# A change to a kernel

A Trainium2 kernel in raw Bass. Each change is traced through the code before it is run; then its result is given, and at the end why.

## The inputs

The reference program's inputs, by name, type and shape:

~~~text
x: float32 [64, 64, 256]
cond_64: float32 [64, 64]
fside_16xSxS_0: float32 [16, 64, 64]
mask_BxS_bf1: bool [64, 64]
mask_BxS_bk0: bool [64, 64]
L0_cond_g_norm: float32 [256]
L0_cond_Wq: float32 [256, 1024]
L0_cond_Wkv: float32 [256, 128]
L0_cond_q_scale: float32 [64]
L0_cond_k_scale: float32 [64]
L0_cond_null_attn_bias: float32 [16]
L0_cond_w0: float32 [1, 256]
L0_cond_b0: float32 [256]
L0_cond_g0: float32 [256]
L0_cond_w1: float32 [256, 256]
L0_cond_b1: float32 [256]
L0_cond_g1: float32 [256]
L0_cond_w2: float32 [256, 16]
L0_cond_b2: float32 [16]
L0_cond_Wout: float32 [1024, 256]
L0_cond_g_out: float32 [256]
L0_ffn_W_fc: float32 [1024, 256]
L0_ffn_W_proj: float32 [256, 1024]
L1_cond_g_in: float32 [256]
L1_cond_null_attn_bias: float32 [16]
L1_cond_Wq: float32 [256, 1024]
L1_cond_Wkv: float32 [256, 128]
L1_cond_Wo: float32 [1024, 256]
L1_cond_g_out: float32 [256]
L1_ffn_g1: float32 [256]
L1_ffn_g2: float32 [256]
L1_ffn_Wq: float32 [256, 256]
L1_ffn_Wkc: float32 [64, 256]
L1_ffn_Wvc: float32 [64, 256]
L1_ffn_Wo: float32 [256, 256]
L1_ffn_Wr: float32 [8, 256]
L1_ffn_expert_bias: float32 [8]
L1_ffn_sW1: float32 [256, 256]
L1_ffn_sW2: float32 [256, 256]
L1_ffn_sW3: float32 [256, 256]
L1_ffn_eW1: float32 [8, 256, 256]
L1_ffn_eW2: float32 [8, 256, 256]
L1_ffn_eW3: float32 [8, 256, 256]
~~~

## The kernel

This version passes the check below. Parts that the changes do not touch are left out, as marked.

~~~python
from contextlib import ExitStack
import concourse.bass as bass
import numpy as np
from concourse import mybir
F32 = mybir.dt.float32
F32R = mybir.dt.float32r
BF16 = mybir.dt.bfloat16
U8 = mybir.dt.uint8
I32 = mybir.dt.int32
ALU = mybir.AluOpType
ACT = mybir.ActivationFunctionType
AX = mybir.AxisListType
P = 128
SEQS, S, D = 64, 64, 256
TILES = SEQS * S // P
KD = D // P
H, DH = 16, 64
INNER = H * DH
CH = INNER // P
# ... lines 20 to 35 left out
E = 8
EP = E + 1
TOP_K = 2
ROUTED = TOP_K * TILES + E
SHARED_SLOT = 1
FIRST = 3 * TILES // 4
# ... lines 42 to 54 stand in the diff
def spikes(y):
    one, mem, n = np.float32(1.0), np.float32(0.0), 0
# ... lines 57 to 67 left out
LEVELS = [least_with(n + 1) for n in range(LIF_STEPS)]
# ... lines 69 to 72 left out
def reach(eng, sem, n):
    if not isinstance(n, int) or n > 0:
        eng.wait_ge(sem, n)
# ... lines 76 to 81 left out
def pipeline(eng, body, ahead, behind, between=None):
# ... lines 83 to 91 left out
        body(2 * pair + 1, 1)
    for i in range(last, TILES + behind):
# ... lines 94 to 100 stand in the diff
    for i in range(BEGUN, FIRST + 2 * BUFS):
        step(i, i % BUFS)
# ... lines 103 to 111 left out
def kind(t, what):
# ... lines 113 to 121 left out
def build(nc, a, out):
    ctx = ExitStack()
    with ctx:
        base = -(-nc.sbuf_base // 64) * 64
        place = {}
        def region(name, nbytes, at=None):
            nonlocal base
            if at is None:
                at, base = base, base + nbytes
            place[name] = [at, at + nbytes]
            return at
        def sb(where, name, shape, dt):
            n = int(np.prod(shape[1:])) * (1 if dt == U8 else 2 if dt == BF16 else 4)
            at, end = place[where]
            place[where][0] = at + -(-n // 32) * 32
            assert place[where][0] <= end, (where, name, place[where][0] - end)
            return nc.alloc_sbuf_tensor_at(name, shape, dt, offset=at)
        K = 1024
# ... lines 140 to 152 left out
        X = sb("x", "X", [P, TILES, D], F32)
        O = sb("o", "O", [P, TILES, D], F32)
        sems = {}
        def sem(name):
            if name not in sems:
                sems[name] = ctx.enter_context(nc.semaphore(name))
            return sems[name]
# ... lines 160 to 163 left out
        psQ = ctx.enter_context(nc.psum_tensor("psQ", [P, 2, 512], F32))
        psS = ctx.enter_context(nc.psum_tensor("psS", [P, 2, 512], F32))
# ... lines 166 to 176 left out
        bias_t = sb("bias", "bias_t", [P, H, S], F32)
# ... lines 178 to 225 left out
        SS = 512 - G2 * CH
# ... lines 227 to 229 left out
        c0 = sb("ffn_work", "c0", [P, G4, D], F32)
        region("second_cT", 8 * K, at=place["stage"][0])
        cT = [[sb(where, f"cT{i}{j}", [P, KD, GT], F32R) for j in range(2)] for i, where in enumerate(("ffn_work", "second_cT"))]
# ... lines 233 to 239 stand in the diff
        fst6 = sb("ffn_work", "fst6", [P, G4, 6], F32)
        fmv = sb("ffn_work", "fmv", [P, G4, 2], F32)
        fve = sb("ffn_work", "fve", [P, G4], F32)
        frs = sb("ffn_work", "frs", [P, G4], F32)
# ... lines 244 to 247 left out
        g1col = sb("blk_w", "g1col", [P, KD], F32)
        g2col = sb("const", "g2col", [P, KD], F32)
# ... lines 250 to 280 left out
        W = nc.alloc_sbuf_tensor_at("W", [P, EP, 2, EW], F32R, offset=w_at)
        raw_w = nc.alloc_sbuf_tensor_at("raw_w", [P, EP, 2, EW], F32, offset=w_at)
# ... lines 283 to 285 left out
        logits = sb("const", "logits", [P, TILES, E], F32)
        iota8 = sb("const", "iota8", [P, E], F32)
        before_f = sb("const", "before_f", [P, P], F32)
        before = sb("const", "before", [P, P], BF16)
# ... lines 290 to 294 left out
        rt = [sb("route2", f"rt{i}", [P, TILES, E], F32) for i in range(4)]
        rc = [sb("route", f"rc{i}", [P, TILES], F32) for i in range(5)]
# ... lines 297 to 299 left out
        iota_tile = sb("route", "iota_tile", [P, ROUTED], F32)
        iota_row = sb("route", "iota_row", [P, P], F32)
        iota_part = sb("route", "iota_part", [P, 1], F32)
        number = sb("route", "number", [P, TOP_K * TILES], F32)
        pos = sb("route", "pos", [P, TOP_K, TILES], F32)
# ... lines 305 to 313 stand in the diff
        rows = sb("tile", "rows", [P, BUFS, D], F32)
        exT = [[sb("tile", f"exT{i}{j}", [P, KD, P], F32R) for j in range(2)] for i in range(2)]
# ... lines 316 to 318 left out
        region("result", 4 * K, at=place["bias"][0] - 4 * K)
        region("more_result", 4 * K, at=route_at)
        result = [sb("more_result" if i < 4 else "result", f"result{i}", [P, D], F32) for i in range(BUFS)]
        source = sb("const", "source", [P, ROUTED + BUFS], I32)
# ... lines 323 to 332 stand in the diff
        lo_kvn = attw + 4 * KD * (2 * INNER + KVN)
        lo_o = attw + 4 * KD * 2 * (INNER + KVN) + 4 * CH * D
        raw_q = nc.alloc_sbuf_tensor_at("raw_q", [P, KD, INNER], F32, offset=lo_q)
        raw_kvn = nc.alloc_sbuf_tensor_at("raw_kvn", [P, KD, KVN], F32, offset=lo_kvn)
        raw_o = nc.alloc_sbuf_tensor_at("raw_o", [P, CH, D], F32, offset=lo_o)
# ... lines 338 to 354 left out
        r_out = sb("relpos", "r_out", [H, P], F32)
        wn_tmp = sb("relpos", "wn_tmp", [P, H, DH], F32)
        rel_dram = nc.dram_tensor("rel_bias", (H, S, P), F32, kind="Internal").ap()
# ... lines 358 to 366 left out
        def nth(L, name, n):
            return n + COUNTS[name] if L["done"] else n
# ... lines 369 to 382 left out
        def _(sp):
            def load_layer(L):
                ld = sem("l_loaded")
# ... lines 386 to 388 left out
                for half in range(2):
                    sp.dma_start(nvcol[half * DH:(half + 1) * DH, :], a["null"][1:2, :].rearrange("o d -> d o"),
                                 allow_slow_non_contiguous=True).then_inc(ld, 16)
                for b in range(2):
                    sp.dma_start(nbias[b * S:(b + 1) * S, :], a[L["nb"]][b:b + 1, :].to_broadcast([S, H])).then_inc(ld, 16)
                for b in range(2):
                    seq = a[L["mask"]].rearrange("(t b) j -> b t j", b=2)[b:b + 1]
                    if L["cosine"]:
                        for half in range(2):
                            row = half * S + b * (S // 2)
                            sp.dma_start(mask_w[row:row + S // 2, :, :], seq.to_broadcast([S // 2, TILES, S // 4])).then_inc(ld, 16)
                    else:
                        sp.dma_start(mask_w[b * S:(b + 1) * S, :, :], seq.to_broadcast([S, TILES, S // 4])).then_inc(ld, 16)
                sp.dma_start(raw_q[:], a[L["wq"]].rearrange("(k p) n -> p k n", p=P)).then_inc(ld, 16)
                sp.dma_start(raw_kvn[:, :, 0:2 * DH], a[L["wkv"]].rearrange("(k p) n -> p k n", p=P)).then_inc(ld, 16)
                sp.dma_start(raw_o[:], a[L["wo"]].rearrange("(k p) n -> p k n", p=P)).then_inc(ld, 16)
            def load_ffn(t):
                if t == 2:
                    sp.dma_start(gout0[:], a["g_out0"].rearrange("(k p) -> p k", p=P), allow_slow_non_contiguous=True).then_inc(sem("f_loaded"), 16)
# ... lines 408 to 411 left out
            def load_block(t):
                if t != TILES - 2:
# ... lines 414 to 421 stand in the diff
                sp.dma_start(raw_bwo[:], a["Wo"].rearrange("(k p) n -> p k n", p=P)).then_inc(ld, 16)
                sp.dma_start(bwr[:], a["Wr"].rearrange("(k p) n -> p k n", p=P)).then_inc(ld, 16)
# ... lines 424 to 435 left out
            for half in range(2):
                for row, name in ((ksc, "k_scale"), (qsc, "q_scale")):
                    sp.dma_start(row[half * DH:(half + 1) * DH, :], a[name].rearrange("(d o) -> d o", o=1),
                                 allow_slow_non_contiguous=True).then_inc(sem("l_loaded"), 16)
            for row, name in ((ksrow, "k_scale"), (qsrow, "q_scale")):
                sp.dma_start(row[:], a[name].rearrange("(o d) -> o d", o=1).to_broadcast([P, DH])).then_inc(sem("l_loaded"), 16)
            for name, key in (("w0", "rw0"), ("b0", "rb0"), ("g0", "rg0"), ("b1", "rb1"), ("g1", "rg1")):
                sp.dma_start(r_rows[name][:], a[key].rearrange("(o d) -> o d", o=1).to_broadcast([P, D])).then_inc(sem("rel_loaded"), 16)
            sp.dma_start(r_w1[:], a["rw1"].rearrange("(k p) n -> p k n", p=P)).then_inc(sem("rel_loaded"), 16)
            sp.dma_start(r_w2[:], a["rw2"].rearrange("(k p) n -> p k n", p=P)).then_inc(sem("rel_loaded"), 16)
# ... lines 446 to 453 stand in the diff
                             bass.AP(rel_dram.tensor, (1 - half) * S * P + S - 1, [[P - 1, S], [2 * S * P, CH], [1, S]])).then_inc(sem("l_braw"), 16)
# ... lines 455 to 460 left out
            sp.dma_start(bias_t[0:S, :, :], a["fside"].rearrange("h i j -> i h j")).then_inc(sem("l_braw"), 16)
# ... lines 462 to 477 stand in the diff
                for half in range(2):
# ... lines 479 to 483 left out
            with sp.Fori(1, TILES // 2) as pair:
# ... lines 485 to 492 stand in the diff
                             xf_all[:, 8 * j:8 * j + 8, :]).then_inc(sem("xf_stored"), 16)
# ... lines 494 to 505 stand in the diff
                sp.dma_start(both[g][:].rearrange("p j k d -> p (j k d)"),
# ... lines 507 to 512 left out
        def _(pool):
# ... lines 514 to 549 left out
            def rel_rstd(k):
                pool.wait_ge(sem("rel_mv"), k + 1)
                nc.gpsimd.tensor_scalar(r_rs[:, 0:1], r_mv[:, 1:2], 1.0, 1e-5, ALU.mult, ALU.add).then_inc(sem("rel_rstd"), 1)
# ... lines 553 to 559 stand in the diff
                else:
                    pool.wait_ge(sem("f_lo"), FC * GROUPS)
                for half in range(2):
                    v = bias_t[half * S:(half + 1) * S, :, :]
                    nc.gpsimd.affine_select(out=v, in_=v, compare_op=ALU.is_ge, fill=NEG, base=0,
                                            pattern=[[0, H], [-1, S]], channel_multiplier=1).then_inc(sem("l_causal"), 1)
                pool.wait_ge(sem("l_causal"), nth(L, "causal", 2))
# ... lines 567 to 681 left out
            def store_result(r, m):
                apart(pool, (sem("e_idx"), r + 1),
                            (sem("e_out"), FIRST + r + 1))
# ... lines 685 to 693 stand in the diff
                fetch(r, r % BUFS)
            turns = (ROUTED - ahead) // BUFS
# ... lines 696 to 704 left out
        def _(act):
            def split_hi(L):
                n = L["n"]
                act.wait_ge(sem("l_loaded"), nth(L, "loaded", LOADED[n]))
                act.wait_ge(sem("l_wn"), nth(L, "wn", KD))
                for k in range(KD):
                    nc.scalar.activation(wkvn[0][:, k, :], raw_kvn[:, k, :], ACT.Copy, scale=gcol[:, k:k + 1]).then_inc(sem("l_whi"), 1)
# ... lines 712 to 721 left out
            def attention(L, between):
                done = L["done"]
                first_bank = QBANKS * PAIRS * (done // TILES)
                def query_bank(i, cc):
# ... lines 726 to 731 left out
                    ins = nc.scalar.activation(qT[g % 2][:, 2 * n:2 * n + 2, :].rearrange("p c q -> p (c q)"), psQ[:, cc, :], ACT.Copy)
                    if L["cosine"]:
                        reach(act, sem("t_ssm"), i + 1)
                        ins = nc.scalar.activation(sqT[cc][:].rearrange("p c q -> p (c q)"), psQ[:, cc, :], ACT.Square)
                    ins.then_inc(sem("t_qev"), 1)
                def step(i):
                    t = i - 1
                    if live(t):
# ... lines 740 to 742 left out
                        if L["cosine"] and t % G2 == 0:
                            act.wait_ge(sem("t_ssm"), i + 1)
                            reach(act, sem("t_qmx"), t // G2)
                            for half, bank in enumerate((psM, psW)):
                                ins = nc.scalar.activation(qss[:].rearrange("p j (c a) -> p j c a", a=2)[:, :, :, half],
# ... lines 748 to 786 left out
                    if live(t) and L["cosine"]:
                        act.wait_ge(sem("t_rk"), t + 1)
                        reach(act, sem("t_kTp"), t)
                        nc.scalar.activation(kn[:], kvs[:, 0:DH].unsqueeze(1).to_broadcast([P, 2, DH]), ACT.Copy,
                                             scale=rk[:, 0:1]).then_inc(sem("t_kn"), 1)
# ... lines 792 to 812 left out
            def second_layer(i):
# ... lines 814 to 823 left out
                elif i == TILES:
                    act.wait_ge(sem("f_loaded"), 48)
                    for k in range(KD):
                        nc.scalar.activation(wfc[0][:, k, :], raw_fc[:, k, :], ACT.Copy, scale=gout0[:, k:k + 1]).then_inc(sem("f_whi"), 1)
# ... lines 828 to 830 left out
            def ffn_in_hi(g, par):
                act.wait_ge(sem("f_cTp"), g + 1)
                reach(act, sem("f_up"), FC * (g - 1))
                nc.scalar.activation(cT[par][0][:], psT[:], ACT.Copy).then_inc(sem("f_chi"), 1)
# ... lines 835 to 838 left out
            def ffn_hi(s, par):
# ... lines 840 to 843 left out
                nc.scalar.activation(hT[par][0][:], hf[par][:], ACT.Copy).then_inc(sem("f_hi"), 1)
# ... lines 845 to 856 stand in the diff
                        split_q_hi(f - 3)
                    elif last and f == 5:
# ... lines 859 to 868 left out
                norm_hi(TILES, t)
# ... lines 870 to 876 stand in the diff
            attention(LAYERS[1], block_weights)
            act.wait_ge(sem("t_oev"), 2 * TILES)
            def block_step(i, par):
                t = i + 2
                if live(t):
# ... lines 882 to 884 left out
                    nc.scalar.activation(sqj[0][:], O[:, t, :], ACT.Square, scale=float(D) ** -0.5, accum_out=ss1[par][:]).then_inc(sem("d_ss1"), 1)
                t = i - 5
                if live(t):
                    act.wait_ge(sem("t_pv"), BLK + t + 1)
                    reach(act, sem("t_wo"), BLK + t)
                    nc.scalar.activation(boT[0][:], psM[:, 0:D].rearrange("p (k q) -> p k q", q=P), ACT.Copy).then_inc(sem("t_ohi"), 1)
# ... lines 891 to 908 left out
                if live(t):
# ... lines 910 to 912 left out
                    nc.scalar.activation(bkT[:], psT[:, 0, D:D + P], ACT.Copy, scale=float(DH) ** -0.5).then_inc(sem("t_kT"), 1)
                t = i - 1
                if live(t):
# ... lines 916 to 918 left out
                    nc.scalar.activation(bk[:], psQ[:, 1, D:D + DH].unsqueeze(1).to_broadcast([P, 2, DH]), ACT.Copy).then_inc(sem("t_kn"), 1)
                    nc.scalar.activation(v_all[:, t, :], psQ[:, 1, D + DH:QKV], ACT.Copy).then_inc(sem("t_vp"), 1)
                t = i
                if live(t):
                    act.wait_ge(sem("t_xTp"), BLK + t + 1)
                    reach(act, sem("t_qp"), 2 * BLK + t)
                    nc.scalar.activation(nxT[0][:], psQ[:, 0, 0:D].rearrange("p (k q) -> p k q", q=P), ACT.Copy).then_inc(sem("t_xhi"), 1)
                t = i - 6
                if live(t):
                    act.wait_ge(sem("d_X1"), t + 1)
# ... lines 929 to 946 stand in the diff
                t = i - 2
                if kind(t, shared):
# ... lines 949 to 952 left out
                if kind(t, shared):
                    act.wait_ge(sem("e_xTp"), t + 1)
                    reach(act, sem("e_up"), t - 1)
                    nc.scalar.activation(exT[par][0][:], psT[:, 1, 0:D].rearrange("p (k q) -> p k q", q=P), ACT.Copy).then_inc(sem("e_xhi"), 1)
                t = i - 4
                if kind(t, shared) == "routed":
# ... lines 959 to 961 left out
                    nc.scalar.activation(result[n][:], psW[:, 0:D], ACT.Copy).then_inc(sem("e_out"), 1)
                t = i - 3
                if kind(t, shared):
                    act.wait_ge(sem("e_hTp"), t + 1)
                    reach(act, sem("e_dn"), t)
# ... lines 967 to 984 stand in the diff
                if i >= TILES:
                    first_half(i - MERGE)
            pipeline(act, block_step, 4, BEHIND, merged)
            def scale_results(g):
                act.wait_ge(*read_back(g))
                for k in ((0, 1) if g % 2 else (1,)):
                    for j in range(G4):
                        t = G4 * g + j
                        ins = nc.scalar.activation(both[g][:, j, k, :], both[g][:, j, k, :], ACT.Copy, scale=top_w[k][:, t:t + 1])
                ins.then_inc(sem("y_scaled"), 1)
# ... lines 995 to 1001 left out
        def _(dve):
# ... lines 1003 to 1032 left out
            def split_lo(L):
                n = L["n"]
                lo = sem("l_wlo")
# ... lines 1036 to 1214 left out
            def ffn_normalise(g):
                dve.wait_ge(sem("f_rs"), g + 1)
                reach(dve, sem("f_cTp"), g)
                for j in range(G4):
                    ins = nc.vector.tensor_scalar(c0[:, j, :], O[:, G4 * g + j, :], fmv[:, j, 0:1], frs[:, j:j + 1],
# ... lines 1220 to 1230 left out
            def fire(g, n, y):
# ... lines 1232 to 1234 left out
                if n == 0:
# ... lines 1236 to 1239 left out
                    reach(dve, sem("f_x1"), g)
                    ins = nc.vector.tensor_scalar(counts, y, LEVELS[0], None, ALU.is_ge)
# ... lines 1242 to 1247 stand in the diff
                else:
                    norm_first(TILES)
                    null_key(LAYERS[1])
                    norm_second(TILES)
                for f in range(FC):
# ... lines 1253 to 1255 left out
                        fire(g - 1, f, y_bank[1 - par][:])
                    if not first and f == FIRES:
# ... lines 1258 to 1263 stand in the diff
            dve.wait_ge(sem("t_oev"), TILES)
            ffn_stats(0)
# ... lines 1266 to 1296 left out
            def block_step(i, par):
# ... lines 1298 to 1347 left out
                if live(t):
                    dve.wait_ge(sem("d_lgp"), t + 1)
                    nc.vector.tensor_tensor(logits[:, t, :], logit_bank(i), ebias[:], ALU.add).then_inc(sem("d_lg"), 1)
                t = i - 3
                if live(t):
                    dve.wait_ge(sem("t_ex"), BLK + t + 1)
                    nc.vector.tensor_reduce(bden[:], be[:], AX.X, ALU.add).then_inc(sem("t_den"), 1)
# ... lines 1355 to 1366 stand in the diff
                    ins = nc.vector.tensor_tensor(lo, raw, hi, ALU.subtract)
                ins.then_inc(sem("e_wlo"), 1)
            chained = 0
            def then(ins):
                nonlocal chained
                chained += 1
                ins.then_inc(sem("r_chain"), 1)
                dve.wait_ge(sem("r_chain"), chained)
            wide = lambda v: v.unsqueeze(2).to_broadcast([P, TILES, E])
            index = iota8[:].unsqueeze(1).to_broadcast([P, TILES, E])
            def below_maximum():
                dve.wait_ge(sem("d_lg"), TILES)
                dve.wait_ge(sem("d_R"), TILES)
# ... lines 1380 to 1389 stand in the diff
            def choose(n):
                then(nc.vector.tensor_reduce(rc[2 + n][:], rt[0][:], AX.X, ALU.max))
                then(nc.vector.tensor_tensor(rt[3][:], rt[0][:], wide(rc[2 + n][:]), ALU.is_lt))
                then(nc.vector.scalar_tensor_tensor(rt[3][:], rt[3][:], float(E), index, ALU.mult, ALU.add))
                then(nc.vector.tensor_reduce(rc[0][:], rt[3][:], AX.X, ALU.min))
                then(nc.vector.tensor_tensor(rt[1 + n][:], index, wide(rc[0][:]), ALU.is_equal))
# ... lines 1396 to 1405 stand in the diff
            in_tile, of_tile = (psS[:, b, 0:TILES * E].rearrange("p (t e) -> p t e", e=E) for b in range(2))
            scans = TILES.bit_length() - 1
            last_upto, place_of = upto[scans % 2], upto[1 - scans % 2]
            ends = end_tile[(E.bit_length() - 1) % 2]
            def scan():
                dve.wait_ge(sem("r_ranked"), 1)
# ... lines 1412 to 1432 left out
            def places():
                then(nc.vector.tensor_tensor(place_of[:], last_upto[:], of_tile, ALU.subtract))
                then(nc.vector.tensor_tensor(place_of[:], place_of[:], in_tile, ALU.add))
                then(nc.vector.scalar_tensor_tensor(place_of[:], n_tiles[:].unsqueeze(1).to_broadcast([P, TILES, E]), float(P),
                                                    place_of[:], ALU.mult, ALU.add))
# ... lines 1438 to 1456 stand in the diff
                then(nc.vector.tensor_reduce(slot_f[0][:], by_end[:], AX.X, ALU.add))
                then(nc.vector.tensor_scalar(slot_f[1][:], slot_f[0][:], float(E - 1), -float(EP), ALU.is_ge, ALU.mult))
# ... lines 1459 to 1465 stand in the diff
                then(nc.vector.tensor_copy(flat[0], part))
# ... lines 1467 to 1479 left out
            def expert_step(i, m, shared=None):
# ... lines 1481 to 1505 left out
                if kind(t, shared):
                    dve.wait_ge(sem("e_hhi"), t + 1)
                    nc.vector.tensor_tensor(ehT[1][:], psT[:, 0, 0:D].rearrange("p (k q) -> p k q", q=P),
                                            ehT[0][:].bitcast(F32), ALU.subtract).then_inc(sem("e_hlo"), 1)
            def first_half(i):
                if i == PROBS:
                    below_maximum()
                elif i == CHOICE:
                    probabilities()
                elif i in (CHOICE + 1, CHOICE + 2):
# ... lines 1516 to 1540 stand in the diff
                if i >= TILES:
                    first_half(i - MERGE)
            pipeline(dve, block_step, 4, BEHIND, merged)
            def sum_results(g):
# ... lines 1545 to 1549 left out
                else:
                    for j in range(G4):
                        t = G4 * g + j
                        ins = nc.vector.scalar_tensor_tensor(X[:, t, :], both[g][:, j, 0, :], top_w[0][:, t:t + 1], X[:, t, :], ALU.mult, ALU.add)
                    ins.then_inc(sem("y_half"), 1)
# ... lines 1555 to 1565 left out
        def _(pe):
            def attention(L, between):
# ... lines 1568 to 1585 left out
                def query_squares(i):
# ... lines 1587 to 1591 left out
                    for cc in range(2):
                        for h in range(2):
                            for j in range(G2):
                                for half in range(2):
                                    for b in range(2):
                                        at = SS + j * CH + 2 * (n + cc) + h
# ... lines 1598 to 1873 left out
            def expert_step(i, m, shared=None):
                other = (m + 1) % 2
                if isinstance(i, int) and i - 1 == FIRST:
                    pe.wait_ge(sem("r_given"), 3)
# ... lines 1878 to 1920 left out
                if kind(t, shared):
                    if isinstance(t, int) and t == 0:
# ... lines 1923 to 1929 stand in the diff
                        for j, (u, w) in enumerate(PASSES):
                            mm = nc.tensor.matmul(psQ[:, other, :], exT[other][u][:, k, :], weights[:, bass.ds(w13_at + w * EW + 2 * k * D, 2 * D)],
                                                  start=(k == 0 and j == 0), stop=(k == KD - 1 and j == 2))
                    mm.then_inc(sem("e_up"), 1)
            def first_half(i):
                if i == BEGUN:
                    pe.wait_ge(sem("d_xfa"), TILES)
                elif i == RANK:
                    pe.wait_ge(sem("r_given"), 2)
# ... lines 1939 to 1949 stand in the diff
                    expert_step(i - MERGE, (i - MERGE) % BUFS, kind(i - MERGE, None))
# ... lines 1951 to 1984 left out
~~~

## The check

Each version is built for the chip and then run in the instruction-level simulator with its race detector on. The run must end, and the outputs must be finite and agree with the reference within bounds. A version can fail by a data race, a semaphore race, a deadlock, NaN or inf, wrong values, a read of memory that it has not written, or a refusal by the build. The simulator fills memory that was never written with NaN and refuses most reads of bytes that still belong to an earlier tile.

## Change 1, to the kernel above

~~~diff
--- before.py
+++ after.py
@@ -42,13 +42,13 @@
 MERGE = TILES + 4
 BEHIND = 10
 BEGUN = TILES + BEHIND - MERGE
-PROBS, CHOICE, RANK, SCAN, ENDS, PLACES, HOT, SLOTS, TABLES = 5, 6, 10, 11, 12, 13, 14, 19, 20
+PROBS, CHOICE, RANK, SCAN, PLACES, HOT, SLOTS, TABLES = 5, 6, 9, 10, 11, 12, 19, 21
+PIECES = 8
 NOWHERE = 1 << 20
 BUFS = 8
 EW = 3 * KD * D
 REL = dict(ln=1, act=2, Tp=3, T=4, mm=5, out=6)
 WHOLE = 1.5 * 2.0 ** 23
-ORDER = (SHARED_SLOT, 2, 3, 4, 0, 5, 6, 7, 8)
 NEG = -1e30
 LIF_STEPS, LIF_BETA, LIF_THRESHOLD = 5, 0.9, 1.0
 FIRES = LIF_STEPS
@@ -94,7 +94,9 @@
         body(i, i % 2)
         if between:
             between(i)
-SPLIT_STEP = ([-4, -3, -2] + [0, 1, 2] + [3, 4, 5] + [10, 10, 10] + [SLOTS] * 3 + [21] * 4 + [22] * 4 + [23] * 4)
+SPLIT_STEP = (-4, -3, -2)
+PRE = 3 * E
+PRE_F = (1, 3, 5)
 SUM_STEP = (103, 104, 105, 106, 107)
 def expert_steps(eng, step, first_half=None, other_half=None):
     end = FIRST + ROUTED
@@ -233,7 +235,8 @@
         hf = [sb("ffn_work", f"hf{i}", [P, GT], F32) for i in range(2)]
         hT = [[sb("ffn_work", f"hT{i}{j}", [P, GT], F32R) for j in range(2)] for i in range(2)]
         cur = sb("ffn_work", "cur", [P, G4 * D], F32)
-        place["ffn_work"][0] += 8 * K
+        pre_raw = sb("ffn_work", "pre_raw", [P, EW], F32)
+        pre_w = [sb("ffn_work", f"pre_w{i}", [P, 2 * D], F32R) for i in range(2)]
         count = sb("ffn_work", "count", [P, G4 * D], BF16)
         up_bank = (psW[:], psM[:])
         y_bank = (psQ, psS)
@@ -305,9 +308,10 @@
         pos_tile = sb("route", "pos_tile", [P, TOP_K * TILES], F32)
         pos_row = sb("route", "pos_row", [P, TOP_K * TILES], F32)
         hot_at = w_at + 5 * 12 * K
-        hot_row = nc.alloc_sbuf_tensor_at("hot_row", [P, TOP_K * TILES, P], BF16, offset=hot_at)
-        hot_tile, hot_part, hot_number = (nc.alloc_sbuf_tensor_at(f"hot_{n}", [P, TOP_K * TILES, ROUTED], BF16, offset=hot_at + 16 * K + 9216 * i)
-                                          for i, n in enumerate(("tile", "part", "number")))
+        region("hot", 12 * K, at=hot_at)
+        HQ = TOP_K * TILES // PIECES
+        hot_row = [sb("hot", f"hot_row{i}", [P, HQ, P], BF16) for i in range(2)]
+        hot_tile, hot_part, hot_number = ([sb("hot", f"hot_{n}{i}", [P, HQ, ROUTED], BF16) for i in range(2)] for n in ("tile", "part", "number"))
         n_tiles = sb("route", "n_tiles", [P, E], F32)
         end_tile = [sb("route", f"end_tile{i}", [P, E], F32) for i in range(2)]
         region("tile", 18 * K, at=place["stage"][0])
@@ -323,10 +327,11 @@
         target = sb("const", "target", [P, ROUTED], I32)
         src = [sb("tile", f"src{i}", [P, 1], I32) for i in range(BUFS)]
         idx = [sb("tile", f"idx{i}", [P, 1], I32) for i in range(BUFS)]
-        by_end = nc.alloc_sbuf_tensor_at("by_end", [1, ROUTED, E], F32, offset=hot_at + 16 * K + 9216 * 3)
+        by_end = nc.alloc_sbuf_tensor_at("by_end", [1, ROUTED, E], F32, offset=place["bias"][0] - 4 * K)
         slot_f = [sb("route", f"slot_f{i}", [1, ROUTED], F32) for i in range(2)]
         both = [nc.alloc_sbuf_tensor_at(f"both{i}", [P, G4, TOP_K, D], F32, offset=w_at + 24 * K + 8 * K * i) for i in range(GROUPS)]
         blank = nc.alloc_sbuf_tensor_at("blank", [1, D], F32, offset=logits_at)
+        w_dram = nc.dram_tensor("split_w", (E, P, 2, EW), F32, kind="Internal").ap()
         xf_dram = nc.dram_tensor("xf", (1 + SEQS * S, D), F32, kind="Internal").ap()
         results = nc.dram_tensor("results", (SEQS * S * TOP_K, D), F32, kind="Internal").ap()
         lo_q = attw + 4 * KD * INNER
@@ -414,8 +419,7 @@
                     return
                 sp.wait_ge(sem("t_sp"), 2 * TILES - G2)
                 ld = sem("d_loaded")
-                for col, name in ((g1col, "g1"), (g2col, "g2")):
-                    sp.dma_start(col[:], a[name].rearrange("(k p) -> p k", p=P), allow_slow_non_contiguous=True).then_inc(ld, 16)
+                sp.dma_start(g1col[:], a["g1"].rearrange("(k p) -> p k", p=P), allow_slow_non_contiguous=True).then_inc(ld, 16)
                 sp.dma_start(gout1[:], a["g_out1"].rearrange("(o d) -> o d", o=1).to_broadcast([P, D])).then_inc(ld, 16)
                 sp.dma_start(ebias[:], a["ebias"].rearrange("(o e) -> o e", o=1).to_broadcast([P, E])).then_inc(ld, 16)
                 sp.dma_start(raw_bqkv[:], a["Wqkv"].rearrange("(k p) n -> p k n", p=P)).then_inc(ld, 16)
@@ -446,8 +450,8 @@
             sp.dma_start(r_b2[:], a["rb2"].rearrange("(h o) -> h o", o=1), allow_slow_non_contiguous=True).then_inc(sem("rel_loaded"), 16)
             sp.dma_start(X[:, 4:TILES, :], x_dram[:, 4:TILES, :]).then_inc(sem("x_in1"), 16)
             sp.wait_ge(sem("rel_turn"), 5 + REL["out"])
-            sp.dma_start(rel_dram, r_out[:].unsqueeze(1).to_broadcast([H, S, P])).then_inc(sem("rel_stored"), 16)
-            sp.wait_ge(sem("rel_stored"), 16)
+            sp.dma_start(rel_dram, r_out[:].unsqueeze(1).to_broadcast([H, S, P])).then_inc(sem("l_braw"), 16)
+            sp.wait_ge(sem("l_braw"), 16)
             sp.dma_start(bias_t[0:S, :, :], bass.AP(rel_dram.tensor, S - 1, [[P - 1, S], [S * P, H], [1, S]])).then_inc(sem("l_braw"), 16)
             for half in range(2):
                 sp.dma_start(swapped(bias_t)[:, :, half, :],
@@ -462,16 +466,28 @@
             for half in range(2):
                 sp.dma_start(swapped(bias_t)[:, :, half, :],
                              a["fside"].rearrange("(c a) i j -> a i c j", a=2)[1 - half]).then_inc(sem("l_braw"), 16)
+            def load_expert(p, to):
+                w13 = to[:, 0:2 * KD * D].rearrange("p (k w n) -> p k w n", k=KD, w=2)
+                for j, w in enumerate(("W1", "W3")):
+                    sp.dma_start(w13[:, :, j, :], a[w][p].rearrange("(k p) n -> p k n", p=P)).then_inc(sem("e_first"), 16)
+                sp.dma_start(to[:, 2 * KD * D:EW].rearrange("p (k n) -> p k n", k=KD),
+                             a["W2"][p].rearrange("(k p) n -> p k n", p=P)).then_inc(sem("e_first"), 16)
+            def load_split(p):
+                sp.dma_start(raw_w[:, (p + 1) % EP, :, :], w_dram[p - 1]).then_inc(sem("e_last"), 16)
+            sp.dma_start(g2col[:], a["g2"].rearrange("(k p) -> p k", p=P), allow_slow_non_contiguous=True).then_inc(sem("e_first"), 16)
+            for g in range(E):
+                reach(sp, sem("e_wlo"), 3 * g)
+                load_expert(g + 1, pre_raw[:])
+                for part in range(3):
+                    sp.wait_ge(sem("e_wlo"), 3 * g + part + 1)
+                    third = slice(part * 2 * D, part * 2 * D + 2 * D)
+                    for w in range(2):
+                        sp.dma_start(w_dram[g, :, w, third], pre_w[w][:].bitcast(F32)).then_inc(sem("w_stored"), 16)
             spread_v(LAYERS[1], load_block)
-            def load_expert(p, slot, done):
-                w13 = raw_w[:, slot, 1, 0:2 * KD * D].rearrange("p (k w n) -> p k w n", k=KD, w=2)
-                for j, w in enumerate(("W1", "W3")):
-                    sp.dma_start(w13[:, :, j, :], a[w][p].rearrange("(k p) n -> p k n", p=P)).then_inc(done, 16)
-                sp.dma_start(raw_w[:, slot, 1, 2 * KD * D:EW].rearrange("p (k n) -> p k n", k=KD),
-                             a["W2"][p].rearrange("(k p) n -> p k n", p=P)).then_inc(done, 16)
             sp.wait_ge(sem("t_oev"), 2 * TILES)
-            for p in range(2):
-                load_expert(p, SHARED_SLOT + p, sem("e_first"))
+            load_expert(0, raw_w[:, SHARED_SLOT, 1, :])
+            sp.wait_ge(sem("w_stored"), 32 * PRE)
+            load_split(1)
             def spread_block_v(t, par):
                 apart(sp, (sem("t_vp"), BLK + t + 1))
                 reach(sp, sem("t_pv"), BLK + t - 1)
@@ -485,8 +501,7 @@
                 spread_block_v(2 * pair, 0)
                 spread_block_v(2 * pair + 1, 1)
             sp.wait_ge(sem("t_qp"), 2 * BLK + TILES)
-            sp.wait_ge(sem("e_whi"), 3)
-            load_expert(2, SHARED_SLOT + 2, sem("e_first"))
+            load_split(2)
             for j in range(4):
                 sp.wait_ge(sem("d_xfa"), 8 * j + 8)
                 sp.dma_start(xf_dram[1:1 + SEQS * S, :].rearrange("(t p) d -> p t d", p=P)[:, 8 * j:8 * j + 8, :],
@@ -494,12 +509,10 @@
             sp.wait_ge(sem("d_R"), TILES)
             sp.wait_ge(sem("d_lg"), TILES)
             sp.wait_ge(sem("d_xfa"), TILES)
-            for p in (3, EP - 1):
-                load_expert(p, (p + 1) % EP, sem("e_rest"))
-            sp.wait_ge(sem("r_ranked"), 2)
-            sp.wait_ge(sem("r_given"), 3)
-            for p in range(4, EP - 1):
-                load_expert(p, p + 1, sem("e_last"))
+            for p in (3, 5, 6, 7, 8):
+                load_split(p)
+            sp.wait_ge(sem("r_ranked"), 1 + PIECES)
+            load_split(4)
             for m in range(BUFS):
                 sp.wait_ge(sem(f"e_stored{m}"), 16 * ROUTED // BUFS)
             for g in range(GROUPS):
@@ -553,7 +566,7 @@
                 pool.wait_ge(sem("rel_rstd"), 2 * k + 1)
                 nc.gpsimd.tensor_tensor(r_rs[:, 1:2], r_rs[:, 0:1], mhalf[:, 0:1], ALU.pow).then_inc(sem("rel_rstd"), 1)
             def causal(L):
-                pool.wait_ge(sem("l_braw"), nth(L, "braw", 48))
+                pool.wait_ge(sem("l_braw"), 16 + nth(L, "braw", 48))
                 pool.wait_ge(sem("t_rstd"), L["done"] + 4 + 1)
                 if L["cosine"]:
                     pool.wait_ge(sem("t_rk"), 1)
@@ -685,9 +698,10 @@
                 nc.gpsimd.indirect_dma_start(out=results, out_offset=bass.IndirectOffsetOnAxis(ap=idx[m][:], axis=0),
                                              in_=result[m][:], in_offset=None, bounds_check=SEQS * S * TOP_K - 1,
                                              oob_is_err=False).then_inc(sem(f"e_stored{m}"), 16)
-            pool.wait_ge(sem("r_hot"), 1)
-            nc.gpsimd.tensor_tensor(hot_number[:], hot_tile[:], number[:].unsqueeze(2).to_broadcast([P, TOP_K * TILES, ROUTED]),
-                                    ALU.mult).then_inc(sem("r_hots"), 1)
+            for c in range(PIECES):
+                pool.wait_ge(sem("r_hot"), c + 1)
+                nc.gpsimd.tensor_tensor(hot_number[c % 2][:], hot_tile[c % 2][:],
+                                        number[:, c * HQ:c * HQ + HQ].unsqueeze(2).to_broadcast([P, HQ, ROUTED]), ALU.mult).then_inc(sem("r_number"), 1)
             pool.wait_ge(sem("xf_stored"), 16 * 5)
             ahead = BUFS + 4
             for r in range(ahead):
@@ -845,12 +859,19 @@
             def ffn_out(g, par):
                 act.wait_ge(sem("f_dn"), FC * g + FC)
                 nc.scalar.activation(cur[:].rearrange("p (a n) -> p a n", a=2), y_bank[par][:], ACT.Copy).then_inc(sem("f_y"), 1)
+            def presplit_hi(g, part):
+                act.wait_ge(sem("e_first"), 48 * g + 64)
+                reach(act, sem("w_stored"), 96 * g + 32 * part)
+                nc.scalar.activation(pre_w[0][:], pre_raw[:, part * 2 * D:part * 2 * D + 2 * D], ACT.Copy,
+                                     scale=g2col[:, part:part + 1] if part < KD else 1.0).then_inc(sem("e_whi"), 1)
             def ffn(g, par, last=False):
                 for f in range(FC):
                     if f == 7 and not last:
                         ffn_in_hi(g + 1, 1 - par)
                     ffn_relu(FC * g + f, f)
                     ffn_hi(FC * g + f, f % 2)
+                    if f in PRE_F:
+                        presplit_hi(g, PRE_F.index(f))
                     if last and f == 2:
                         split_hi(LAYERS[1])
                     elif last and f in (3, 4):
@@ -870,7 +891,7 @@
             ffn_out(GROUPS - 1, 1)
             def block_weights(i):
                 if i == TILES:
-                    act.wait_ge(sem("d_loaded"), 16 * 7)
+                    act.wait_ge(sem("d_loaded"), 16 * 6)
                     for k in range(KD):
                         nc.scalar.activation(bqkv[0][:, k, :], raw_bqkv[:, k, :], ACT.Copy, scale=g1col[:, k:k + 1]).then_inc(sem("d_whi"), 1)
                     nc.scalar.activation(bwo[0][:], raw_bwo[:], ACT.Copy).then_inc(sem("d_whi"), 1)
@@ -929,18 +950,10 @@
                     reach(act, sem("d_ms2"), t - 1)
                     reach(act, sem("d_ss2"), t)
                     nc.scalar.activation(sqj[1][:], O[:, t, :], ACT.Square, scale=float(D) ** -0.5, accum_out=ss2[par][:]).then_inc(sem("d_ss2"), 1)
-            def split_expert(n, part):
-                if (n, part) == (0, 0):
-                    act.wait_ge(sem("e_first"), 2 * 48)
-                elif (n, part) == (2, 0):
-                    act.wait_ge(sem("e_first"), 3 * 48)
-                elif (n, part) == (3, 0):
-                    act.wait_ge(sem("e_rest"), 2 * 48)
-                elif (n, part) == (5, 0):
-                    act.wait_ge(sem("e_last"), 4 * 48)
-                slot = ORDER[n]
+            def split_shared(part):
+                act.wait_ge(sem("e_first"), 16 + 48 * EP)
                 third = slice(part * 2 * D, part * 2 * D + 2 * D)
-                nc.scalar.activation(W[:, slot, 0, third], raw_w[:, slot, 1, third], ACT.Copy,
+                nc.scalar.activation(W[:, SHARED_SLOT, 0, third], raw_w[:, SHARED_SLOT, 1, third], ACT.Copy,
                                      scale=g2col[:, part:part + 1] if part < KD else 1.0).then_inc(sem("e_whi"), 1)
             def expert_step(i, m, shared=None):
                 par = m % 2
@@ -967,18 +980,17 @@
                     nc.scalar.activation(ehT[0][:], psT[:, 0, 0:D].rearrange("p (k q) -> p k q", q=P), ACT.Copy).then_inc(sem("e_hhi"), 1)
             def first_half(i):
                 if i == PROBS:
-                    act.wait_ge(sem("r_exp_in"), 1)
+                    act.wait_ge(sem("r_exp"), 1)
                     nc.scalar.activation(rt[0][:], rt[0][:], ACT.Exp).then_inc(sem("r_exp"), 1)
                 elif i == HOT:
-                    act.wait_ge(sem("r_exp_in"), 2)
+                    act.wait_ge(sem("r_exp"), 3)
                     nc.scalar.activation(rc[4][:], rc[4][:], ACT.Exp).then_inc(sem("r_exp"), 1)
-                elif i in (HOT + 1, HOT + 2):
-                    act.wait_ge(sem("r_hot"), 1)
-                    k = slice((i - HOT - 1) * TILES, (i - HOT) * TILES)
-                    nc.scalar.activation(hot_part[:, k, :], hot_tile[:, k, :], ACT.Copy, scale=iota_part[:, 0:1]).then_inc(sem("r_hots"), 1)
-                for piece in range(3 * EP):
-                    if SPLIT_STEP[piece] == i:
-                        split_expert(piece // 3, piece % 3)
+                if HOT <= i < HOT + PIECES:
+                    c = i - HOT
+                    act.wait_ge(sem("r_hot"), c + 1)
+                    nc.scalar.activation(hot_part[c % 2][:], hot_tile[c % 2][:], ACT.Copy, scale=iota_part[:, 0:1]).then_inc(sem("r_part"), 1)
+                if i in SPLIT_STEP:
+                    split_shared(SPLIT_STEP.index(i))
             def merged(i):
                 if i >= MERGE:
                     expert_step(i - MERGE, (i - MERGE) % BUFS, kind(i - MERGE, None))
@@ -1242,6 +1254,14 @@
                 else:
                     ins = nc.vector.scalar_tensor_tensor(counts, y, LEVELS[n], counts, ALU.is_ge, ALU.add)
                 ins.then_inc(done, 1)
+            def presplit_lo(g, part):
+                dve.wait_ge(sem("e_whi"), 3 * g + part + 1)
+                raw = pre_raw[:, part * 2 * D:part * 2 * D + 2 * D]
+                if part < KD:
+                    ins = nc.vector.scalar_tensor_tensor(pre_w[1][:], raw, g2col[:, part:part + 1], pre_w[0][:].bitcast(F32), ALU.mult, ALU.subtract)
+                else:
+                    ins = nc.vector.tensor_tensor(pre_w[1][:], raw, pre_w[0][:].bitcast(F32), ALU.subtract)
+                ins.then_inc(sem("e_wlo"), 1)
             def ffn(g, par, first=False, last=False):
                 if not last:
                     ffn_stats(g + 1)
@@ -1258,6 +1278,8 @@
                         add_to_x(g - 1)
                     if not last and f == 2:
                         ffn_normalise(g + 1)
+                    if f in PRE_F:
+                        presplit_lo(g, PRE_F.index(f))
                     if last and f == 4:
                         norm_third(TILES)
                         split_lo(LAYERS[1])
@@ -1355,12 +1377,11 @@
                     dve.wait_ge(sem("t_den"), BLK + t + 1)
                     nc.vector.reciprocal(brd[:], bden[:]).then_inc(sem("t_rden"), 1)
             dve.wait_ge(sem("xf_stored"), 16)
-            def split_expert(n, part):
-                slot = ORDER[n]
-                dve.wait_ge(sem("e_whi"), 3 * n + part + 1)
+            def split_shared(part):
+                dve.wait_ge(sem("e_whi"), PRE + part + 1)
                 third = slice(part * 2 * D, part * 2 * D + 2 * D)
-                hi = W[:, slot, 0, third].bitcast(F32)
-                lo, raw = W[:, slot, 1, third], raw_w[:, slot, 1, third]
+                hi = W[:, SHARED_SLOT, 0, third].bitcast(F32)
+                lo, raw = W[:, SHARED_SLOT, 1, third], raw_w[:, SHARED_SLOT, 1, third]
                 if part < KD:
                     ins = nc.vector.scalar_tensor_tensor(lo, raw, g2col[:, part:part + 1], hi, ALU.mult, ALU.subtract)
                 else:
@@ -1380,10 +1401,10 @@
                 dve.wait_ge(sem("const_pool"), CONSTANTS + 6)
                 dve.wait_ge(sem("d_xfa"), TILES)
                 then(nc.vector.tensor_reduce(rc[0][:], logits[:], AX.X, ALU.max))
-                nc.vector.tensor_tensor(rt[0][:], logits[:], wide(rc[0][:]), ALU.subtract).then_inc(sem("r_exp_in"), 1)
+                nc.vector.tensor_tensor(rt[0][:], logits[:], wide(rc[0][:]), ALU.subtract).then_inc(sem("r_exp"), 1)
                 nc.vector.tensor_copy(before[:], before_f[:]).then_inc(sem("r_given"), 1)
             def probabilities():
-                dve.wait_ge(sem("r_exp"), 1)
+                dve.wait_ge(sem("r_exp"), 2)
                 then(nc.vector.tensor_reduce(rc[0][:], rt[0][:], AX.X, ALU.add))
                 then(nc.vector.reciprocal(rc[1][:], rc[0][:]))
                 then(nc.vector.tensor_tensor(rt[0][:], rt[0][:], wide(rc[1][:]), ALU.mult))
@@ -1396,10 +1417,10 @@
                 if n == 0:
                     then(nc.vector.scalar_tensor_tensor(rt[0][:], rt[1][:], -2.0, rt[0][:], ALU.mult, ALU.add))
                 else:
-                    nc.vector.tensor_tensor(rc[4][:], rc[3][:], rc[2][:], ALU.subtract).then_inc(sem("r_exp_in"), 1)
+                    nc.vector.tensor_tensor(rc[4][:], rc[3][:], rc[2][:], ALU.subtract).then_inc(sem("r_exp"), 1)
                     nc.vector.tensor_tensor(chosen[:], rt[1][:], rt[2][:], ALU.add).then_inc(sem("r_given"), 1)
             def top_weights():
-                dve.wait_ge(sem("r_exp"), 2)
+                dve.wait_ge(sem("r_exp"), 4)
                 then(nc.vector.tensor_scalar(rc[0][:], rc[4][:], 1.0, None, ALU.add))
                 then(nc.vector.reciprocal(top_w[0][:], rc[0][:]))
                 then(nc.vector.tensor_tensor(top_w[1][:], rc[4][:], top_w[0][:], ALU.mult))
@@ -1438,19 +1459,21 @@
                 for k in range(TOP_K):
                     then(nc.vector.tensor_tensor(rt[1 + k][:], rt[1 + k][:], place_of[:], ALU.mult))
                     then(nc.vector.tensor_reduce(pos[:, k, :], rt[1 + k][:], AX.X, ALU.add))
-            def one_hot_tiles():
+            def pos_parts():
                 at = pos[:].rearrange("p k t -> p (k t)")
                 then(nc.vector.tensor_scalar(pos_tile[:], at, 1.0 / P, -(P - 1) / (2.0 * P), ALU.mult, ALU.add))
                 then(nc.vector.tensor_scalar(pos_tile[:], pos_tile[:], WHOLE, None, ALU.add))
                 then(nc.vector.tensor_scalar(pos_tile[:], pos_tile[:], -WHOLE, None, ALU.add))
-                nc.vector.tensor_tensor(hot_tile[:], iota_tile[:].unsqueeze(1).to_broadcast([P, TOP_K * TILES, ROUTED]),
-                                        pos_tile[:].unsqueeze(2).to_broadcast([P, TOP_K * TILES, ROUTED]), ALU.is_equal).then_inc(sem("r_hot"), 1)
                 then(nc.vector.scalar_tensor_tensor(pos_row[:], pos_tile[:], -float(P), at, ALU.mult, ALU.add))
+            def one_hot_tiles(c):
+                q = slice(c * HQ, c * HQ + HQ)
+                reach(dve, sem("r_ranked"), c if c > 1 else 0)
+                nc.vector.tensor_tensor(hot_tile[c % 2][:], iota_tile[:].unsqueeze(1).to_broadcast([P, HQ, ROUTED]),
+                                        pos_tile[:, q].unsqueeze(2).to_broadcast([P, HQ, ROUTED]), ALU.is_equal).then_inc(sem("r_hot"), 1)
             def one_hot_rows(c):
-                n = TOP_K * TILES // 4
-                q = slice(c * n, c * n + n)
-                nc.vector.tensor_tensor(hot_row[:, q, :], iota_row[:].unsqueeze(1).to_broadcast([P, n, P]),
-                                        pos_row[:, q].unsqueeze(2).to_broadcast([P, n, P]), ALU.is_equal).then_inc(sem("r_hots"), 1)
+                q = slice(c * HQ, c * HQ + HQ)
+                nc.vector.tensor_tensor(hot_row[c % 2][:], iota_row[:].unsqueeze(1).to_broadcast([P, HQ, P]),
+                                        pos_row[:, q].unsqueeze(2).to_broadcast([P, HQ, P]), ALU.is_equal).then_inc(sem("r_hots"), 1)
             def tile_slots():
                 then(nc.vector.tensor_tensor(by_end[:], iota_tile[0:1, :].unsqueeze(2).to_broadcast([1, ROUTED, E]),
                                              ends[0:1, :].unsqueeze(1).to_broadcast([1, ROUTED, E]), ALU.is_ge))
@@ -1459,7 +1482,7 @@
                 then(nc.vector.scalar_tensor_tensor(slot_f[1][:], slot_f[0][:], float(SHARED_SLOT + 1), slot_f[1][:], ALU.add, ALU.add))
                 nc.vector.tensor_scalar(slots[:], slot_f[1][:], float(2 * EW), None, ALU.mult).then_inc(sem("r_given"), 1)
             def row_tables():
-                dve.wait_ge(sem("r_ranked"), 2)
+                dve.wait_ge(sem("r_ranked"), 1 + PIECES)
                 part, num = psS[:, 0, 0:ROUTED], psS[:, 1, 0:ROUTED]
                 flat = [rt[n][:].rearrange("p t e -> p (t e)")[:, 0:ROUTED] for n in range(4)]
                 nc.vector.memset(source[:, ROUTED:], 0)
@@ -1516,25 +1539,24 @@
                     choose(i - CHOICE - 1)
                 elif i == SCAN:
                     scan()
-                elif i == ENDS:
                     tile_ends()
                 elif i == PLACES:
                     places()
-                elif i == HOT:
-                    one_hot_tiles()
-                elif HOT < i <= HOT + 4:
-                    one_hot_rows(i - HOT - 1)
-                elif i == SLOTS:
-                    tile_slots()
+                    pos_parts()
                 elif i == TABLES:
                     row_tables()
                     for r in range(TABLES + BUFS - FIRST + 1):
                         copy_source(r, r)
                 elif i == TABLES + 1:
                     top_weights()
-                for piece in range(3 * EP):
-                    if SPLIT_STEP[piece] == i:
-                        split_expert(piece // 3, piece % 3)
+                if HOT < i <= HOT + PIECES:
+                    one_hot_rows(i - HOT - 1)
+                if HOT <= i < HOT + PIECES:
+                    one_hot_tiles(i - HOT)
+                if i == SLOTS:
+                    tile_slots()
+                if i in SPLIT_STEP:
+                    split_shared(SPLIT_STEP.index(i))
             def merged(i):
                 if i >= MERGE:
                     expert_step(i - MERGE, (i - MERGE) % BUFS, kind(i - MERGE, None))
@@ -1923,7 +1945,10 @@
                         pe.wait_ge(sem("d_xff"), MERGE - 9)
                         pe.wait_ge(sem("t_vp"), BLK + TILES)
                     if isinstance(t, int) and t in (0, FIRST):
-                        pe.wait_ge(sem("e_wlo"), 3 * EP if t else 3)
+                        if t:
+                            pe.wait_ge(sem("e_last"), 16 * E)
+                        else:
+                            pe.wait_ge(sem("e_wlo"), 3 * EP)
                     pe.wait_ge(sem("e_xlo"), t + 1)
                     reach(pe, sem("e_h"), t - 1)
                     for k in range(KD):
@@ -1939,11 +1964,14 @@
                     for b, what in enumerate((before, ones)):
                         mm = nc.tensor.matmul(psS[:, b, 0:TILES * E], what[:], chosen[:].rearrange("p t e -> p (t e)"), start=True, stop=True)
                     mm.then_inc(sem("r_ranked"), 1)
-                elif i == SLOTS:
-                    pe.wait_ge(sem("r_hots"), 4 + 2 + 1)
+                elif HOT < i <= HOT + PIECES:
+                    c = i - HOT - 1
+                    for ready in ("r_hots", "r_part", "r_number"):
+                        pe.wait_ge(sem(ready), c + 1)
                     for b, what in enumerate((hot_part, hot_number)):
-                        for q in range(TOP_K * TILES):
-                            mm = nc.tensor.matmul(psS[:, b, 0:ROUTED], hot_row[:, q, :], what[:, q, :], start=(q == 0), stop=(q == TOP_K * TILES - 1))
+                        for q in range(HQ):
+                            mm = nc.tensor.matmul(psS[:, b, 0:ROUTED], hot_row[c % 2][:, q, :], what[c % 2][:, q, :],
+                                                  start=(c == 0 and q == 0), stop=(c == PIECES - 1 and q == HQ - 1))
                     mm.then_inc(sem("r_ranked"), 1)
             def merged(i):
                 if i >= MERGE:
~~~

### Trace

**Step 1, the hunks in order.**
- Constants: the `PROBS..TABLES` steps move, `ENDS` goes, `PIECES = 8` arrives, `ORDER` goes.
- `SPLIT_STEP` becomes three entries; `PRE = 24`, `PRE_F = (1, 3, 5)`.
- `ffn_work`: an 8 KiB skip becomes `pre_raw` and two `pre_w`.
- `hot_*`: double-buffered eighths in a 12 KiB region at `hot_at`.
- `by_end` moves to `place["bias"][0] - 4 * K`; `w_dram` is new.
- SP: `g2col` leaves `d_loaded`; `rel_stored` folds into `l_braw`; `load_expert`, `load_split` and a store loop use `e_first`, `w_stored`, `e_last`; load order and waits change.
- Pool: `causal` waits 16 more; `hot_number` goes piece by piece on `r_number`.
- ACT: `presplit_hi`, `d_loaded` 16*6, `split_shared`, `r_exp` chain, `hot_part` pieces on `r_part`.
- DVE: `presplit_lo`, `split_shared`, `r_exp`, `pos_parts`, piecewise one-hots, `row_tables` wait.
- PE: `e_last` at FIRST, `e_wlo` 27 at t = 0, piecewise matmuls into `psS`.

**Step 2, the step numbers.** TILES is 32, so MERGE = 36 and BEGUN = 6. `choose` runs at 7 and 8, RANK at 9, scan plus `tile_ends` at 10, `places` plus `pos_parts` at 11, tile pieces at 12 to 19, row pieces and matmuls at 13 to 20, slots at 19, tables at 21, weights at 22, all below FIRST = 24. `SPLIT_STEP.index(i)` on a tuple gives parts 0, 1, 2 at -4, -3, -2. No consumer's step comes before its producer's.

**Step 3, does the merged `r_exp` admit a wrong increment?** DVE raises it to 1, ACT waits 1 and raises it to 2, DVE waits 2 in `probabilities`, raises it to 3 in `choose(1)`, ACT waits 3 and raises it to 4, and DVE waits 4. Each increment sits behind a wait on the one before, so only one increment can meet each threshold.

**Step 4, `l_braw`.** The relative store adds 16 and SP waits 16 before reading it back. Three bias loads bring 64, and `16 + nth(L, "braw", 48)` asks 64. Layer 1 adds three loads, giving 112; the wait follows provided `COUNTS["braw"]` is 48, a left-out line consistent with three loads per layer.

**Step 5, `d_loaded`.** Loads now are g1col, gout1, ebias, raw_bqkv, raw_bwo and bwr: six, 96, which meets `16 * 6`. Any other wait on it stands in left-out lines.

**Step 6, the expert input.** `e_first` gets 16 from g2col and 48 per expert. For g = 0, ACT waits 64, the full total so far, so no partial completion counts. For g = 3 it waits 208 = 16 + 4*48. SP loads expert g+1 only after `e_wlo` reaches 3g: all DVE reads of `pre_raw`, hence the ACT reads behind `e_whi`, are finished. For g = 7 the total is 400; the shared load makes 448, and `16 + 48 * EP` is 448. The overwrite of `pre_raw` is closed.

**Step 7, the stores of `pre_w`.** Part n = 3g + part is stored by two DMAs, 32 together. `reach(act, sem("w_stored"), 96 * g + 32 * part)` asks 32n before ACT rewrites `pre_w[0]`; DVE rewrites `pre_w[1]` after the following `e_whi`. At g = 0 part 1 that is 32, at g = 4 part 2 it is 448, at g = 7 part 2 it is 736. The next store pair waits for `e_wlo` n+1, so store pairs never overlap. Source is bitcast to F32 and the target is F32: no cast, hence legal on SP's queue, as the Trainium skill's DMA page allows casts only from GpSimd.

**Step 8, can SP, ACT and DVE lock in the FFN?** ACT at f = 3 waits for part 0's stores; SP issues them at `e_wlo` 3g+1, which DVE gives at its own f = 1. DVE at f waits for `e_whi` that ACT emits at f after `ffn_hi`. In the last group ACT emits part 1 before `split_q_hi(0)`. SP's `spread_v(LAYERS[1], ...)` now follows this loop; its first use is in the second attention, after the FFN. No cycle appears in the printed lines.

**Step 9, are `pre_*` bytes free?** They take 6144 + 2*2048 = 10240 bytes against 8192 skipped. `sb` asserts the limit, and the region size is unseen. Whether layer 0 still uses `ffn_work` when the first `pre_raw` load goes depends on the left-out lines before the fside load. At the other end, the final `pre_w` stores are waited for only by SP's `32 * PRE` after `t_oev`; whether layer 1 buffers overlap them is unseen too. This remains open as a risk, with no printed line that shows an overlap.

**Step 10, the split copies.** SP waits `w_stored` 768, all 24 pairs, before `load_split(1)`, so DRAM is complete. `load_split(p)` reads `w_dram[p-1]` into slot (p+1)%9: 1 to slot 2, 4 to slot 5, 8 to slot 0; `tile_slots` subtracts EP for expert 7, also slot 0. Eight loads add 128 and PE waits `16 * E` = 128 at FIRST. `e_wlo` is 24 + 3 = 27 = `3 * EP` at t = 0. Loading both halves of slots 2 and 3 earlier touches their high halves at 24 and 36 KiB from `w_at`; the old loads there took only the low halves. What earlier buffers lie there is left out.

**Step 11, slots 6 to 8 and 5.** Hot data takes 4*1024 + ... must be counted properly: `hot_row` is 8*128*2 = 2048 bytes, twice, 4096; the others are 8*72*2 = 1152, six of them, 6912. The total is 11008 of 12288, inside slot 5. So loads to 6, 7, 8 and 0 miss it, and slot 5 waits for `r_ranked` 9, the last matmul. The dropped `r_given` 3 guarded `by_end`, which has left W.

**Step 12, `by_end`.** 72*8*4 = 2304 bytes on partition 0 now lie over `result4` to `result6`, whose region has the same expression if `bias` is not extended between. DVE reads it before `r_given` 3; PE waits `r_given` 3 before the routed matmuls, and ACT writes `result` only from their output. Ordered.

**Step 13, the one-hot ring.** For c = 2 DVE waits `r_ranked` 2, meaning RANK plus piece 0; for c = 7 it waits 7, pieces 0 to 5. PE had itself waited for ACT, Pool and DVE of that piece, so `hot_tile`, `hot_part`, `hot_number` and `hot_row` of that parity are all free; `one_hot_rows(c)` comes after `one_hot_tiles(c)`'s wait. PE at piece c needs rows c, which DVE issues before `one_hot_tiles(c + 1)`; no cycle. `start` is set once per bank and `stop` at piece 7, and the printed expert work uses other PSUM tensors, so the sum survives. DVE's reads of `in_tile` precede `r_hots`, and `row_tables` waits 9.

**Step 14, operands.** `presplit_lo` reads two SBUF tensors starting at partition 0, one quadrant; `hot_number` on Pool stays in SBUF. Semaphores: three names go and three arrive.

**Step 15, forecast.** Every printed count and buffer turn closes. The riskiest new access is ACT's rewrite of `pre_w[0]` while its store is in flight, closed by `reach(act, sem("w_stored"), 96 * g + 32 * part)`. What remains is overlap with unseen layouts, which would show as a data race. A pass is the likelier result.

Verdict before the run: it passes the check (chance of passing: 66 in 100).

### Result

The version read memory that it had not written, or went out of bounds.

~~~text
RuntimeError: Attempt to read data for sbuf tensor W_197 (id: 154) accessed memory that's potentially conflicting with
  - raw_w_198 (line 285, 
~~~

## Trying a fix

The message refuses a read through `W` (W_197, id 154) of bytes conflicting with `raw_w` (raw_w_198, line 285); it is cut after that line number. Both tensors start at `w_at`. Before the change, ACT and DVE wrote both split halves through `W`. Now `load_split` sends the finished halves by DMA to `raw_w[:, (p + 1) % EP, :, :]`, and nothing rewrites slots 0 and 2 to 8 through `W`. PE waits for `e_last` 128 at `FIRST`, then its `matmul` reads them through `weights`, likely a flat view of `W`. The wait orders the data, but the bytes belong to the other tensor. The repair must name `W` at the write, covering all eight loads. Plain float32r would be a cast, so the destination needs a float32 bitcast. The shared expert still goes through `raw_w` and is rewritten through `W`.

~~~diff
--- before.py
+++ after.py
@@ -474,5 +474,5 @@
                              a["W2"][p].rearrange("(k p) n -> p k n", p=P)).then_inc(sem("e_first"), 16)
             def load_split(p):
-                sp.dma_start(raw_w[:, (p + 1) % EP, :, :], w_dram[p - 1]).then_inc(sem("e_last"), 16)
+                sp.dma_start(W[:, (p + 1) % EP, :, :].bitcast(F32), w_dram[p - 1]).then_inc(sem("e_last"), 16)
             sp.dma_start(g2col[:], a["g2"].rearrange("(k p) -> p k", p=P), allow_slow_non_contiguous=True).then_inc(sem("e_first"), 16)
             for g in range(E):
~~~

All eight copies now write as `W`, the tensor that the matmuls read, while both DMA sides remain float32. Addresses, byte counts and the `e_last` total of 128 stay the same, so no space or semaphore total moves. A build rule about float32 writers of a float32r matmul operand may refuse the bitcast. An overlap of the early loads into slots 2 and 3 with left-out buffers could also show. A pass is more likely than not. Chance of passing: 77 in 100.

The patched version passed the check.

The run confirms that writing the eight copies as `W` ends the refusal, and that neither the bitcast nor the early loads into slots 2 and 3 fail this check. It does not show that PE's `matmul` was the refused read; that rests on the code, and the line that defines `weights` is left out. The patch only quiets the check: addresses, bytes and waits stay as they were. It gives up no overlap and no part of the change. The patched version was not run on a chip.

## Why change 1 failed

The deciding rule is read from the check's statement, the message and the passing run: bytes count as belonging to the tensor that last wrote them, and most reads under the other name at the same offset are refused. Before the change `split_expert` protected the reads, since ACT wrote the high half and DVE the low half of each slot under `W`.

On a chip the patch alters nothing, as address, bytes and waits are unchanged. By the code, the values were already produced as F32R in `pre_w`. PE waits for all 8 × 16 = 128 increments, which by the Trainium skill's DMA page means that the data has landed. Only the checker objects here; no chip run shows it.

The trace in hindsight. Step 10 went wrong. It noted that `load_split(p)` reads `w_dram[p-1]` into slot (p+1)%9, checked slots and counts (128 and 27, both right), and left open only which earlier buffers lie there. It assumed that a landed DMA into the right bytes suffices, and never asked under which name PE reads them.

The printed code pointed to the answer, though the definition of `weights` is left out: the replacement `split_shared` covers `SHARED_SLOT` alone, while `W` and `raw_w` share `w_at`.

Step 15 named ACT's rewrite of `pre_w[0]` as the riskiest access and expected any failure to be a data race. The riskier one was the read of slots loaded through `raw_w`. Step 9's open layout risk was not what the run met, and the patched version passed with those layouts unchanged. Step 11's sum of 11008 bytes, slots and waits stand, though the step opens with a stray unfinished figure.

To carry over. When a change removes the pass that rewrote loaded bytes under the consumer's tensor name and loads them directly, check that the load writes through that same name where two tensors share an offset, since this simulator refuses most such reads otherwise.
